# Thinning the semaphore waits of the expert-tile pipeline across the SP, PE, ACT and DVE queues

A Trainium2 kernel in raw Bass, reviewed for correctness before it was run.

## The reference

~~~python
import numpy as np
import jax
import jax.numpy as jnp
def _softmax(x, axis=-1):
    return jax.nn.softmax(x, axis=axis)
def _gelu(x):
    return jax.nn.gelu(x, approximate=True)
def _silu(x):
    return jax.nn.silu(x)
def _sigmoid(x):
    return jax.nn.sigmoid(x)
def _layernorm(x, axis=-1, eps=1e-05):
    m = jnp.mean(x, axis=axis, keepdims=True)
    v = jnp.var(x, axis=axis, keepdims=True)
    return (x - m) / jnp.sqrt(v + eps)
def _scatter_add(tgt, idx, src, axis=0):
    return tgt.at[idx].add(src)
def _segment_sum(src, seg, n):
    return jax.ops.segment_sum(src, seg, n)
kernel_name = 'mk_lm_tower_d1_tok_ids512_r4_b9d835'
def setup_inputs(seed: int=0):
    np.random.seed(seed)
    _w = jnp.asarray
    def _rec_inputs():
        import jax
        import jax.numpy as jnp
        _rk = jax.random.key(seed)
        x = jax.random.randint(jax.random.fold_in(_rk, 1), (16, 256), 0, 64, jnp.int32)
        return x
    x = _rec_inputs()
    def _L0_tok_setup():
        import jax, jax.numpy as jnp
        import numpy as np
        NGRAM_SIZES = (2, 3, 4)
        HASH_VOCAB = 25000
        EMBED_DIM = 128
        BATCH, SEQ = (8, 1024)
        def _ngram_hash_ids(byte_sequence, n):
            L = byte_sequence.shape[1] - n + 1
            h = jnp.zeros((byte_sequence.shape[0], L), dtype=jnp.int64)
            for j in range(n):
                h = (h * 64 + byte_sequence[:, j:j + L]) % HASH_VOCAB
            return h
        def _ngram_embed(byte_sequence, table, n):
            B, S = byte_sequence.shape
            ids = _ngram_hash_ids(byte_sequence, n)
            emb = table[ids]
            out = jnp.zeros((B, S, table.shape[1]), dtype=table.dtype)
            c = n // 2
            return out.at[:, c:c + emb.shape[1]].set(emb)
        key = jax.random.key(seed)
        ks = jax.random.split(key, 6)
        return {'byte_sequence': jax.random.randint(ks[0], (BATCH, SEQ), 0, 64, dtype=jnp.int64), 'emb_2': jax.random.normal(ks[1], (HASH_VOCAB, EMBED_DIM), dtype=jnp.float32), 'emb_3': jax.random.normal(ks[2], (HASH_VOCAB, EMBED_DIM), dtype=jnp.float32), 'emb_4': jax.random.normal(ks[3], (HASH_VOCAB, EMBED_DIM), dtype=jnp.float32), 'proj_w': jax.random.normal(ks[4], (EMBED_DIM, len(NGRAM_SIZES) * EMBED_DIM), dtype=jnp.float32) * 0.02, 'proj_b': jax.random.normal(ks[5], (EMBED_DIM,), dtype=jnp.float32) * 0.02}
    _L0_tok_all = _L0_tok_setup()
    _L0_tok_in = {k: v for k, v in _L0_tok_all.items() if k in ('emb_2', 'emb_3', 'emb_4', 'proj_w', 'proj_b')}
    del _L0_tok_all
    def _L0_attn_setup():
        import jax, jax.numpy as jnp
        import numpy as np
        THRE = 4.0
        EPS = 1e-05
        @jax.custom_vjp
        def spike(x):
            return jnp.floor(jnp.clip(x, 0.0, THRE) + 0.5)
        def _spike_fwd(x):
            return (spike(x), x)
        def _spike_bwd(x, g):
            return (g * ((x > 0) & (x < THRE)).astype(g.dtype),)
        spike.defvjp(_spike_fwd, _spike_bwd)
        key = jax.random.key(seed)
        k0, k1, k2 = jax.random.split(key, 3)
        B, N, C = (4, 256, 128)
        x = jax.random.normal(k0, (B, N, C), jnp.float32)
        Wqkv = jax.random.normal(k1, (3 * C, C), jnp.float32) * C ** (-0.5)
        gamma = jnp.ones((3 * C,), jnp.float32)
        beta = jnp.zeros((3 * C,), jnp.float32)
        Wproj = jax.random.normal(k2, (C, C), jnp.float32) * C ** (-0.5)
        bproj = jnp.zeros((C,), jnp.float32)
        return {'x': x, 'Wqkv': Wqkv, 'gamma': gamma, 'beta': beta, 'Wproj': Wproj, 'bproj': bproj}
    _L0_attn_all = _L0_attn_setup()
    _L0_attn_in = {k: v for k, v in _L0_attn_all.items() if k in ('Wqkv', 'gamma', 'beta', 'Wproj', 'bproj')}
    del _L0_attn_all
    def _L0_ffn_setup():
        import jax, jax.numpy as jnp
        import numpy as np
        H = 128
        I = 256
        E = 32
        K = 2
        key = jax.random.key(seed)
        ks = jax.random.split(key, 9)
        s = 0.02
        return {'hidden_states': jax.random.normal(ks[0], (2, 1024, H), dtype=jnp.float32), 'Wgate': jax.random.normal(ks[1], (H, E), dtype=jnp.float32) * s, 'bgate': jnp.zeros((E,), dtype=jnp.float32), 'Wg': jax.random.normal(ks[2], (E, H, I), dtype=jnp.float32) * s, 'bg': jnp.zeros((E, I), dtype=jnp.float32), 'Wu': jax.random.normal(ks[3], (E, H, I), dtype=jnp.float32) * s, 'bu': jnp.zeros((E, I), dtype=jnp.float32), 'Wd': jax.random.normal(ks[4], (E, I, H), dtype=jnp.float32) * s, 'bd': jnp.zeros((E, H), dtype=jnp.float32)}
    _L0_ffn_all = _L0_ffn_setup()
    _L0_ffn_in = {k: v for k, v in _L0_ffn_all.items() if k in ('Wgate', 'bgate', 'Wg', 'bg', 'Wu', 'bu', 'Wd', 'bd')}
    del _L0_ffn_all
    return {'x': x, 'L0_tok_emb_2': _L0_tok_in['emb_2'], 'L0_tok_emb_3': _L0_tok_in['emb_3'], 'L0_tok_emb_4': _L0_tok_in['emb_4'], 'L0_tok_proj_w': _L0_tok_in['proj_w'], 'L0_tok_proj_b': _L0_tok_in['proj_b'], 'L0_attn_Wqkv': _L0_attn_in['Wqkv'], 'L0_attn_gamma': _L0_attn_in['gamma'], 'L0_attn_beta': _L0_attn_in['beta'], 'L0_attn_Wproj': _L0_attn_in['Wproj'], 'L0_attn_bproj': _L0_attn_in['bproj'], 'L0_ffn_Wgate': _L0_ffn_in['Wgate'], 'L0_ffn_bgate': _L0_ffn_in['bgate'], 'L0_ffn_Wg': _L0_ffn_in['Wg'], 'L0_ffn_bg': _L0_ffn_in['bg'], 'L0_ffn_Wu': _L0_ffn_in['Wu'], 'L0_ffn_bu': _L0_ffn_in['bu'], 'L0_ffn_Wd': _L0_ffn_in['Wd'], 'L0_ffn_bd': _L0_ffn_in['bd']}
def reference(x, L0_tok_emb_2, L0_tok_emb_3, L0_tok_emb_4, L0_tok_proj_w, L0_tok_proj_b, L0_attn_Wqkv, L0_attn_gamma, L0_attn_beta, L0_attn_Wproj, L0_attn_bproj, L0_ffn_Wgate, L0_ffn_bgate, L0_ffn_Wg, L0_ffn_bg, L0_ffn_Wu, L0_ffn_bu, L0_ffn_Wd, L0_ffn_bd):
    import jax
    import jax.numpy as jnp
    def _L0_tok_ref(byte_sequence, emb_2, emb_3, emb_4, proj_w, proj_b):
        import jax, jax.numpy as jnp
        import numpy as np
        NGRAM_SIZES = (2, 3, 4)
        HASH_VOCAB = 25000
        EMBED_DIM = 128
        BATCH, SEQ = (8, 1024)
        def _ngram_hash_ids(byte_sequence, n):
            L = byte_sequence.shape[1] - n + 1
            h = jnp.zeros((byte_sequence.shape[0], L), dtype=jnp.int64)
            for j in range(n):
                h = (h * 64 + byte_sequence[:, j:j + L]) % HASH_VOCAB
            return h
        def _ngram_embed(byte_sequence, table, n):
            B, S = byte_sequence.shape
            ids = _ngram_hash_ids(byte_sequence, n)
            emb = table[ids]
            out = jnp.zeros((B, S, table.shape[1]), dtype=table.dtype)
            c = n // 2
            return out.at[:, c:c + emb.shape[1]].set(emb)
        tables = (emb_2, emb_3, emb_4)
        combined = jnp.concatenate([_ngram_embed(byte_sequence, t, n) for t, n in zip(tables, NGRAM_SIZES)], axis=-1)
        return jnp.einsum('bsk,dk->bsd', combined, proj_w) + proj_b
    def _L0_attn_ref(x, Wqkv, gamma, beta, Wproj, bproj):
        import jax, jax.numpy as jnp
        import numpy as np
        THRE = 4.0
        EPS = 1e-05
        @jax.custom_vjp
        def spike(x):
            return jnp.floor(jnp.clip(x, 0.0, THRE) + 0.5)
        def _spike_fwd(x):
            return (spike(x), x)
        def _spike_bwd(x, g):
            return (g * ((x > 0) & (x < THRE)).astype(g.dtype),)
        spike.defvjp(_spike_fwd, _spike_bwd)
        B, N, C = x.shape
        H = 8
        hd = C // H
        scale = hd ** (-0.5)
        xs = spike(x)
        qkv = jnp.einsum('bnc,dc->bnd', xs, Wqkv)
        mu = qkv.mean(axis=(0, 1))
        var = qkv.var(axis=(0, 1))
        qkv = (qkv - mu) * jax.lax.rsqrt(var + EPS) * gamma + beta
        qkv = qkv.reshape(B, N, 3, H, hd).transpose(2, 0, 3, 1, 4)
        q = spike(qkv[0])
        k = spike(qkv[1])
        v = spike(qkv[2])
        attn = jnp.einsum('bhnd,bhmd->bhnm', q, k)
        attn = spike(attn)
        out = jnp.einsum('bhnm,bhmd->bhnd', attn, v) * scale
        out = out.transpose(0, 2, 1, 3).reshape(B, N, C)
        out = spike(out)
        return jnp.einsum('bnc,dc->bnd', out, Wproj) + bproj
    def _L0_ffn_ref(hidden_states, Wgate, bgate, Wg, bg, Wu, bu, Wd, bd):
        import jax, jax.numpy as jnp
        import numpy as np
        H = 128
        I = 256
        E = 32
        K = 2
        B, S, Hs = hidden_states.shape
        x = hidden_states.reshape(-1, Hs)
        probs = jax.nn.softmax(x @ Wgate + bgate, axis=-1)
        router_w, sel = jax.lax.top_k(probs, K)
        comb = (jax.nn.one_hot(sel, E, dtype=x.dtype) * router_w[..., None]).sum(axis=1)
        def body(acc, xs):
            Wg_e, bg_e, Wu_e, bu_e, Wd_e, bd_e, w_e = xs
            h = jax.nn.silu(x @ Wg_e + bg_e) * (x @ Wu_e + bu_e)
            acc = acc + w_e[:, None] * (h @ Wd_e + bd_e)
            return (acc, None)
        acc0 = jnp.zeros_like(x)
        acc, _ = jax.lax.scan(body, acc0, (Wg, bg, Wu, bu, Wd, bd, comb.T))
        return acc.reshape(B, S, Hs)
    h = _L0_tok_ref(x, L0_tok_emb_2, L0_tok_emb_3, L0_tok_emb_4, L0_tok_proj_w, L0_tok_proj_b)
    h = h + _L0_attn_ref(_layernorm(h, axis=-1), L0_attn_Wqkv, L0_attn_gamma, L0_attn_beta, L0_attn_Wproj, L0_attn_bproj)
    h = h + _L0_ffn_ref(_layernorm(h, axis=-1), L0_ffn_Wgate, L0_ffn_bgate, L0_ffn_Wg, L0_ffn_bg, L0_ffn_Wu, L0_ffn_bu, L0_ffn_Wd, L0_ffn_bd)
    return h
_drawn_inputs = setup_inputs
def setup_inputs(seed=0):
    import zlib
    import numpy as np
    out = dict(_drawn_inputs(seed))
    spreads = {'L0_attn_gamma': (1.0, 0.2),
     'L0_attn_beta': (0.0, 0.1),
     'L0_attn_bproj': (0.0, 0.291),
     'L0_ffn_bgate': (0.0, 0.8),
     'L0_ffn_bg': (0.0, 0.8),
     'L0_ffn_bu': (0.0, 0.8),
     'L0_ffn_bd': (0.0, 0.8)}
    factors = {'L0_ffn_Wgate': 8.0, 'L0_ffn_Wg': 8.0, 'L0_ffn_Wu': 8.0, 'L0_ffn_Wd': 8.0}
    for name, (base, spread) in spreads.items():
        noise = np.random.default_rng([zlib.crc32(name.encode()), seed]).standard_normal(out[name].shape)
        drawn = base * np.exp(spread * noise) if base else spread * noise
        out[name] = jnp.asarray(drawn.astype(out[name].dtype))
    for name, factor in factors.items():
        out[name] = (out[name] * factor).astype(out[name].dtype)
    return out
~~~

## The kernel before

This version passed the check below.

Parts that the change does not touch are left out, as marked.

~~~python
from contextlib import ExitStack
import concourse.bass as bass
from concourse import mybir
F32 = mybir.dt.float32
BF16 = mybir.dt.bfloat16
I16 = mybir.dt.int16
I32 = mybir.dt.int32
U32 = mybir.dt.uint32
ALU = mybir.AluOpType
ACT = mybir.ActivationFunctionType
AX = mybir.AxisListType.X
P = 128
B, S = 16, 256
NTOK = B * S
TPB = S // P
NT = NTOK // P
C = 128
NG = 3
VOCAB = 64
HASHED = 25000
HALO = 2
EPS = 1e-5
CAP = 4.0
HALF_UP = 2.0 ** -22
NE = 32
TOPK = 2
EPR = NE // B
FF = 256
FC = FF // P
REGION = NTOK + P
ROW = C + 4
NPAIR = TOPK * NTOK
NTILE = 96
NO_PAIR = 2.0 ** 30
ROUNDS = 4
RR = 4
BIG = 1.5 * 2.0 ** 23
FG = 4
NFG = NT // FG
FILL = (1, 2, 8, 10)
KEEP = (2, 1)
def live(b, n=B):
    return not isinstance(b, int) or 0 <= b < n
def last_gather(s):
    return isinstance(s, int) and s == B - 1
def upto(b, n=B):
    return min(b, n) if isinstance(b, int) else b
def after(eng, sem, count):
    if not isinstance(count, int) or count > 0:
        eng.wait_ge(sem, count)
def hold(eng, sem, count):
    if not isinstance(count, int) or count > 0:
        eng.wait_ge(sem, count)
        eng.nop(nofuse=True)
# ... lines 55 to 62 left out
def build(nc, x, emb, proj_w, proj_b, Wqkv, gamma, beta, Wproj, bproj, Wgate, bgate,
          Wg, bg, Wu, bu, Wd, bd, out):
    ctx = ExitStack()
    with ctx:
        def sb(name, shape, dt):
            return ctx.enter_context(nc.sbuf_tensor(name, shape, dt))
        sems = {}
        def sem(name):
            if name not in sems:
                sems[name] = ctx.enter_context(nc.semaphore(name))
            return sems[name]
        regions = nc.dram_tensor("regions", [NE * REGION, ROW], F32, kind="Internal").ap()
        results = nc.dram_tensor("results", [NPAIR, C], F32, kind="Internal").ap()
# ... lines 76 to 170 left out
        GU = 2 * FF + 2 * FC
        wgu_mem = sb("wgu_mem", [P, NE * GU], F32)
        wgu = wgu_mem[:, :].rearrange("p (e n) -> p e n", n=GU)
        wd = sb("wd", [P, NE, FC, C], F32)
        bias_f = sb("bias_f", [NE, 2 * FF + C], F32)
# ... lines 176 to 192 left out
        XR = 8
        YR = 4
        WR = 4
        pair_i = sb("pair_i", [P, XR, 1], U32)
        xg = grams_mem[:, 0:XR * ROW].rearrange("p (r c) -> p r c", r=XR)
        tile_e = grams_mem[:, XR * ROW:XR * ROW + P]
        yy = row_mem[:, 0:YR * C].rearrange("p (r c) -> p r c", r=YR)
        xgT = row_mem[:, YR * C:YR * C + 2 * P].rearrange("p (r c) -> p r c", r=2)
# ... lines 201 to 206 left out
        spare = NT * NE
        wr = late[:, spare:spare + WR * GU].rearrange("p (r n) -> p r n", r=WR)
        bias_r = late[0:NE, spare:spare + C]
        bias_m = att_mem[0:NE, 2 * (spare + C):2 * (spare + C) + C]
        bank = [ctx.enter_context(nc.psum_tensor(f"bank{i}", [P, 512], F32)) for i in range(8)]
        def rows_sent(b, w):
            return 16 * TPB * TOPK * (b - w) // RR if isinstance(b, int) else 16 * TPB * TOPK // RR * (b - w)
        block = ctx.enter_context(nc.Block())
        @block.sync
        def _(sp):
            xr = x.rearrange("b (t p) -> (b t) p", p=P)
            sp.wait_ge(sem("tok_clear"), 1)
            sp.dma_start(tok_i[:, HALO:HALO + P], xr).then_inc(sem("tok_in"), 16)
            sp.dma_start(tok_i[1:NT, 0:HALO], xr[0:NT - 1, P - HALO:P]).then_inc(sem("tok_in"), 16)
            sp.dma_start(tok_i[0:NT - 1, HALO + P:], xr[1:NT, 0:2]).then_inc(sem("tok_in"), 16)
            sp.dma_start(wemb[:, :], proj_w).then_inc(sem("wemb_in"), 16)
            sp.dma_start(projb_bc[:, :], proj_b.rearrange("(a n) -> a n", a=1).to_broadcast([P, C]))\
                .then_inc(sem("projb_in"), 16)
            sp.dma_start(wqkv[:, :, :], Wqkv.rearrange("(g p) c -> p g c", p=P)).then_inc(sem("wattn_in"), 16)
            sp.dma_start(wproj[:, :], Wproj).then_inc(sem("wattn_in"), 16)
            sp.dma_start(rows7[0:3, :], gamma.rearrange("(g p) -> g p", p=P)).then_inc(sem("wattn_in"), 16)
            sp.dma_start(rows7[3:6, :], beta.rearrange("(g p) -> g p", p=P)).then_inc(sem("wattn_in"), 16)
            sp.dma_start(rows7[6:7, :], bproj.rearrange("(a p) -> a p", a=1)).then_inc(sem("wattn_in"), 16)
            sp.dma_start(wgate[:, :], Wgate).then_inc(sem("wgate_in"), 16)
            sp.dma_start(bgate_bc[:, :], bgate.rearrange("(a n) -> a n", a=1).to_broadcast([P, NE]))\
                .then_inc(sem("wgate_in"), 16)
            sp.dma_start(bias_f[:, 0:FF], bg).then_inc(sem("bias_in"), 16)
            sp.dma_start(bias_f[:, FF:2 * FF], bu).then_inc(sem("bias_in"), 16)
            sp.dma_start(bias_f[:, 2 * FF:], bd).then_inc(sem("bias_in"), 16)
            with sp.Fori(0, B) as b:
                sp.wait_ge(sem("grams_used"), b + 1)
                e = b * EPR
                sp.dma_start(wgu[:, bass.ds(e, EPR), 0:FF], Wg[bass.ds(e, EPR)].rearrange("e h i -> h e i"))\
                    .then_inc(sem("experts_in"), 16)
                sp.dma_start(wgu[:, bass.ds(e, EPR), FF:2 * FF], Wu[bass.ds(e, EPR)].rearrange("e h i -> h e i"))\
                    .then_inc(sem("experts_in"), 16)
                sp.dma_start(wd[:, bass.ds(e, EPR)], Wd[bass.ds(e, EPR)].rearrange("e (c p) h -> p e c h", p=P))\
                    .then_inc(sem("experts_in"), 16)
            sp.wait_ge(sem("pad_made"), 1)
            sp.dma_start(regions.rearrange("(e r) c -> r e c", e=NE)[0:P],
                         pad_row[:, :].rearrange("p (a c) -> p a c", a=1).to_broadcast([P, NE, ROW]))\
                .then_inc(sem("pads_in"), 16)
            sp.wait_ge(sem("map_made"), 1)
            for w in range(RR):
                sp.wait_ge(sem(f"rows_sent{w}"), 16 * TPB * TOPK * B // RR)
            def load_tile(j, u):
                start = sp.value_load(tmap[0:1, bass.ds(P + j, 1)], min_val=0, max_val=NE * REGION - P)
                after(sp, sem("x_turned"), j - XR + 1)
                after(sp, sem("pair_kept"), j - XR + 1)
                sp.dma_start(xg[:, u, :], regions[bass.ds(start, P), :]).then_inc(sem(f"x_in{u}"), 16)
            steps(sp, 0, 8, 11, XR, NTILE - 1, load_tile)
            for u in range(XR):
                sp.wait_ge(sem(f"y_sent{u}"), 16 * NTILE // XR)
            res = results.rearrange("(t p k) c -> p t k c", k=TOPK, p=P)
            for g in range(NFG):
                sp.dma_start(y_fin[:, g], res[:, g * FG:(g + 1) * FG]).then_inc(sem(f"fin_in{g}"), 16)
        @block.gpsimd
        def _(pool):
            pool.memset(tok_i[:, :], 0).then_inc(sem("tok_clear"), 1)
            pool.memset(ident[:, :], 0.0).then_inc(sem("pool_c"), 1)
            pool.memset(before[:, :], 0.0).then_inc(sem("pool_c"), 1)
            pool.memset(pad_row[:, :], 0.0).then_inc(sem("pool_c"), 1)
            pool.wait_ge(sem("pool_c"), 3)
            pool.affine_select(out=ident[:, :], in_=ident[:, :], compare_op=ALU.not_equal, fill=1.0,
                               base=0, pattern=[[-1, P]], channel_multiplier=1).then_inc(sem("ident_made"), 1)
            pool.affine_select(out=before[:, :], in_=before[:, :], compare_op=ALU.is_ge, fill=1.0,
                               base=0, pattern=[[-1, P]], channel_multiplier=1).then_inc(sem("before_made"), 1)
            pool.memset(pad_row[:, C:C + 1], NO_PAIR).then_inc(sem("pad_made"), 1)
            pool.iota(part_i[:, :], pattern=[[0, 1]], base=0, channel_multiplier=1).then_inc(sem("iotas"), 1)
            pool.iota(number[:, :], pattern=[[TOPK * P, NT]], base=0, channel_multiplier=TOPK,
                      allow_small_or_imprecise_dtypes=True).then_inc(sem("iotas"), 1)
            pool.iota(iota_e[:, :], pattern=[[1, NE]], base=0, channel_multiplier=0,
                      allow_small_or_imprecise_dtypes=True).then_inc(sem("iotas"), 1)
            pool.iota(region0[:, :], pattern=[[REGION, NE]], base=P, channel_multiplier=0,
                      allow_small_or_imprecise_dtypes=True).then_inc(sem("iotas"), 1)
            pool.wait_ge(sem("ids_made"), 1)
            def gather(b, u):
                hold(pool, sem(f"grams_in{u}"), 16 * TPB * NG * ((b - u) // 2) if isinstance(b, int)
                      else 8 * TPB * NG * (b - u))
                pool.tensor_copy(id_ring[:, u, :].rearrange("p (t n) -> p t n", n=NG),
                                 ids[:, bass.ds(b * TPB, TPB), :]).then_inc(sem("ids_staged"), 1)
                hold(pool, sem("ids_staged"), b + 1)
                hold(pool, sem("grams_used"), b - 1)
                for t in range(TPB):
                    for n in range(NG):
                        k = t * NG + n
                        pool.indirect_dma_start(grams[:, u, t, n, :], None, emb[n],
                                                bass.IndirectOffsetOnAxis(ap=id_ring[:, u, k:k + 1], axis=0))\
                            .then_inc(sem(f"grams_in{u}"), 16)
            steps(pool, 0, 2, 7, 2, B - 1, gather)
            pool.wait_ge(sem("pads_in"), 16)
            def dispatch(s, u):
                b, w = s - 3, (u - 3) % RR
                if live(b):
                    hold(pool, sem(f"rows_sent{w}"), rows_sent(b, w))
                    pool.tensor_copy(row[:, w, :, C:C + 1],
                                     number[:, bass.ds(b * TPB, TPB)].rearrange("p (t a) -> p t a", a=1))\
                        .then_inc(sem("numbered"), 1)
                b, v = s, u % 2
# ... lines 306 to 314 left out
                if live(b):
                    hold(pool, sem("top_made"), b + 1)
                    pool.tensor_copy(lg_all[:, bass.ds(b * TPB, TPB), :], lg[:, :, :]).then_inc(sem("lg_kept"), 1)
                b, w = s - 5, (u - 5) % RR
                if live(b):
                    hold(pool, sem("numbered"), b + 1)
                    hold(pool, sem("slot_made"), b + 1)
                    for i in range(TPB * TOPK):
                        pool.indirect_dma_start(
                            regions, bass.IndirectOffsetOnAxis(ap=slot[:, w, i:i + 1], axis=0),
                            row[:, w, i // TOPK, :], None).then_inc(sem(f"rows_sent{w}"), 16)
            steps(pool, 0, 5, 2, 4, B + 4, dispatch)
            def collect(j, u):
                hold(pool, sem("y_made"), j + 1)
                pool.indirect_dma_start(
                    results, bass.IndirectOffsetOnAxis(ap=pair_i[:, u, :], axis=0), yy[:, u % YR, :], None,
                    bounds_check=NPAIR - 1, oob_is_err=False).then_inc(sem(f"y_sent{u}"), 16)
            steps(pool, 0, 4, 11, XR, NTILE - 1, collect)
        @block.tensor
        def _(pe):
# ... lines 335 to 367 left out
            def embed(s, u):
                if not last_gather(s):
                    turn(s, u)
                b, v = s - 1, 1 - u
# ... lines 372 to 381 left out
                if live(b):
# ... lines 383 to 386 left out
                    for t in range(TPB):
                        last = pe.matmul(bank[7][:, 0:C + 1], xs[:, v, t, 0:C], xs[:, v, t, :],
                                         start=(isinstance(b, int) and b == 0 and t == 0),
                                         stop=(isinstance(b, int) and b == B - 1 and t == TPB - 1))
                    last.then_inc(sem("xs_turned"), 1)
                if last_gather(s):
# ... lines 393 to 429 left out
            def attend(s, u):
# ... lines 431 to 474 left out
                if live(b):
                    after(pe, sem("qk_read"), b)
                    for g in range(2):
                        for part in range(3):
                            last = pe.matmul(bank[4][:, g * S:(g + 1) * S], qkT3[:, part, g * C:(g + 1) * C],
                                             xsT[:, bass.ds(b * S, S)], start=(part == 0), stop=(part == 2))
                    last.then_inc(sem("qk_out"), 1)
                if live(s):
# ... lines 483 to 491 left out
                                             att[:, v, 2 * c + g // 2, g % 2, par, :],
                                             start=(i == 0), stop=(i == 3))
                    last.then_inc(sem("attended"), 1)
                b, w = s - 3, (u - 3) % RR
                if live(b):
                    pe.wait_ge(sem("row_made"), b + 1)
                    after(pe, sem("logits_made"), b)
                    after(pe, sem("slot_read"), b - 1)
                    for t in range(TPB):
                        last = pe.transpose(bank[7][:, t * P:(t + 1) * P], row[:, w, t, 0:C], ident[:, :])
                    last.then_inc(sem("x2_turned"), 1)
                if live(s):
                    scores(s, u % 2, 3)
                b = s + 1
                if live(b):
                    after(pe, sem("v_read"), b)
                    after(pe, sem("h2_made"), b - 2)
                    for t in range(TPB):
                        for part in range(3):
                            pe.matmul(bank[5][:, t * C:(t + 1) * C], xsT[:, bass.ds(b * S + t * P, P)],
                                      vT3[:, part, :], start=(part == 0), stop=False)
                        last = pe.matmul(bank[5][:, t * C:(t + 1) * C], onesb[0:3, :], bv3[:, :], start=False, stop=True)
                    last.then_inc(sem("v_out"), 1)
            steps(pe, -1, 5, 2, 4, B + 4, attend)
            pe.wait_ge(sem("total_made"), 1)
            pe.matmul(bank[0][:, 0:NE], onesb[:, :], total[:, :], start=True, stop=True).then_inc(sem("counted"), 1)
            pe.wait_ge(sem("map_cols"), 1)
            for i in range(2):
                pe.matmul(bank[1][0:1, i * P:(i + 1) * P], mapf[:, i:i + 1], ident[:, :], start=True, stop=True)
            pe.matmul(bank[1][:, 2 * P:3 * P], mapf[:, 0:1].to_broadcast([P, P]), ident[:, :], start=True, stop=True)\
                .then_inc(sem("map_turned"), 1)
            pe.wait_ge(sem("map_made"), 1)
            pe.wait_ge(sem("bias3_made"), 1)
            pe.wait_ge(sem("experts_in"), 16 * 3 * B)
            pe.wait_ge(sem("slot_read"), B)
            def expert_tile(j, u):
                if live(j, NTILE):
                    pe.wait_ge(sem("xgT_made"), j + 1)
                    pe.wait_ge(sem("weights_staged"), j + 1)
                    after(pe, sem("hh_made"), j - 1)
                    for c in range(2 * FC):
                        last = pe.matmul(bank[u % 2][:, c * P:(c + 1) * P], wr[:, u % WR, c * P:(c + 1) * P],
                                         xgT[:, u % 2, :], start=True, stop=True)
                    last.then_inc(sem("gu_out"), 1)
                i = j - 2
                if live(i, NTILE):
                    w = u % 2
                    e = pe.value_load(tmap[0:1, bass.ds(i, 1)], min_val=0, max_val=NE - 1)
                    pe.wait_ge(sem("hh_made"), i + 1)
                    after(pe, sem("y_made"), i - 1)
                    yb = bank[6 + w]
                    pe.matmul(yb[:, 0:C], sel3[:, bass.ds(e, 1)].to_broadcast([3 * NE, P]),
                              bias3[:, :], start=True, stop=False)
                    for c in range(FC):
                        last = pe.matmul(yb[:, 0:C], hhT[:, w, c * P:(c + 1) * P],
                                         wd[:, bass.ds(e, 1), c, :].rearrange("p a n -> p (a n)"),
                                         start=False, stop=(c == FC - 1))
                    last.then_inc(sem("y_out"), 1)
                i = j + 2
                if live(i, NTILE):
                    w = (u + 2) % XR
                    pe.wait_ge(sem(f"x_in{w}"), 16 * (i // XR + 1) if isinstance(i, int) else 2 * (i - w) + 16)
                    after(pe, sem("xgT_made"), i - 1)
                    pe.transpose(bank[2 + w % 2][:, 0:P], xg[:, w, 0:C], ident[:, :]).then_inc(sem("x_turned"), 1)
            steps(pe, -2, 3, 11, XR, NTILE + 1, expert_tile)
        @block.scalar
        def _(act):
            act.wait_ge(sem("cols_made"), 1)
            def turn(s, u):
                b, v = s, u
                if live(b):
                    act.wait_ge(sem("grams_used"), b + 1)
                    after(act, sem("projected"), b - 1)
                    act.activation(gramsT[:, v, 2, 2:S - 1], bank[2 * v + 1][:, 2:S - 1], ACT.Copy)\
                        .then_inc(sem("gramsT_b"), 1)
            def embed(s, u):
                if not last_gather(s):
                    turn(s, u)
                b, v = s - 1, 1 - u
                if live(b):
                    act.wait_ge(sem("stats_made"), b + 1)
                    act.activation(sd[:, v, :], mv[:, v, :, 1], ACT.Sqrt, bias=eps[:, :]).then_inc(sem("sd_made"), 1)
                    act.wait_ge(sem("nmr_made"), b + 1)
                    after(act, sem("xs_made"), b - 1)
                    for t in range(TPB):
                        last = act.activation(xi[:, v, t, :],
                                              h_all[:, bass.ds(b * TPB + t, 1), :].rearrange("p a c -> p (a c)"),
                                              ACT.Relu, scale=rstd[:, v, t:t + 1], bias=nmr[:, v, t:t + 1])
                    last.then_inc(sem("xi_made"), 1)
                b = s - 2
                if live(b):
                    act.wait_ge(sem("xs_turned"), b + 1)
                    act.activation(xsT[:, bass.ds(b * S, S)], bank[6][:, 0:S // 2].bitcast(BF16), ACT.Copy)\
                        .then_inc(sem("xsT_made"), 1)
                if last_gather(s):
                    turn(s, u)
            steps(act, 0, 4, 5, 2, B + 1, embed)
            act.wait_ge(sem("bn_var"), 1)
            act.activation(bn_sd[:, :], muvar[:, 1, :], ACT.Sqrt, bias=eps[:, :]).then_inc(sem("bn_sd"), 1)
            act.wait_ge(sem("bn_made"), 1)
            def att_upper(b, v, q):
                act.wait_ge(sem("scored1"), 4 * b + (q + 1))
# ... lines 594 to 597 left out
            def attend(s, u):
# ... lines 599 to 612 left out
                if live(b):
                    act.wait_ge(sem("nmr2_made"), b + 1)
                    after(act, sem(f"rows_sent{w}"), rows_sent(b, w))
                    for t in range(TPB):
                        last = act.activation(row[:, w, t, 0:C],
                                              h_all[:, bass.ds(b * TPB + t, 1), :].rearrange("p a c -> p (a c)"),
                                              ACT.Identity, scale=rstd[:, v, t:t + 1], bias=nmr[:, v, t:t + 1])
                    last.then_inc(sem("row_made"), 1)
                b, v = s + 1, (u + 1) % 2
                if live(b):
                    act.wait_ge(sem("qk_out"), b + 1)
                    after(act, sem("qk_made"), b - 1)
                    act.activation(qi[:, v, :], bank[4][:, 0:S], ACT.Relu, scale=bn_a[:, 0:1], bias=bn_bh[:, 0:1])
                    act.activation(ki[:, v, :], bank[4][:, S:2 * S], ACT.Relu, scale=bn_a[:, 1:2], bias=bn_bh[:, 1:2])\
                        .then_inc(sem("qk_read"), 1)
                if live(s):
                    att_upper(s, u % 2, 2)
                if live(s):
                    att_upper(s, u % 2, 3)
                b = s - 3
                if live(b):
                    act.wait_ge(sem("x2_turned"), b + 1)
                    after(act, sem("routed"), b)
                    act.activation(x2T[:, :], bank[7][:, 0:S], ACT.Copy).then_inc(sem("x2T_made"), 1)
                b, v = s - 1, (u - 1) % 2
                if live(b):
                    act.wait_ge(sem("attended"), b + 1)
                    act.wait_ge(sem("o_bias_made"), b + 1)
                    after(act, sem("oT_made"), b - 1)
                    act.activation(oi[:, v, :], bank[6][:, 0:S], ACT.Identity, scale=o_scale[:, :], bias=o_bias[:, v:v + 1])\
                        .then_inc(sem("o_read"), 1)
            steps(act, -1, 5, 2, 4, B + 2, attend)
            act.wait_ge(sem("shifted"), 1)
            act.activation(e_all[:, :, :], e_all[:, :, :], ACT.Exp)
            act.activation(e2[:, :], e2[:, :], ACT.Exp).then_inc(sem("exps_made"), 1)
            act.wait_ge(sem("map_made"), 1)
            act.wait_ge(sem("experts_in"), 16 * 3 * B)
            act.wait_ge(sem("biases_made"), 1)
            def expert_tile(j, u):
                if live(j + 2, NTILE):
                    e = act.value_load(tmap[0:1, bass.ds(j + 2, 1)], min_val=0, max_val=NE - 1)
                i = j + 2
                if live(i, NTILE):
                    after(act, sem("hh_made"), i - WR + 1)
                    act.activation(wr[:, (u + 2) % WR, :], wgu[:, bass.ds(e, 1), :].rearrange("p a n -> p (a n)"),
                                   ACT.Copy).then_inc(sem("weights_staged"), 1)
                if live(j, NTILE):
                    act.wait_ge(sem("gu_out"), j + 1)
                    after(act, sem("hh_made"), j - 1)
                    for c in range(FC):
                        last = act.activation(sg[:, u % 2, c * P:(c + 1) * P], bank[u % 2][:, c * P:(c + 1) * P],
                                              ACT.Silu, bias=wr[:, u % WR, 2 * FF + c:2 * FF + c + 1])
                    last.then_inc(sem("silu_made"), 1)
            steps(act, -2, 4, 11, XR, NTILE - 1, expert_tile)
            o = out.rearrange("b (t p) c -> p (b t) c", p=P)
            for g in range(NFG):
                act.wait_ge(sem("fin_made"), g + 1)
                act.dma_start(o[:, g * FG:(g + 1) * FG, :], h_all[:, g * FG:(g + 1) * FG, :]).then_inc(sem("out_written"), 16)
            act.wait_ge(sem("out_written"), 16 * NFG)
        @block.vector
        def _(dve):
            chained = [0]
            def chain(ins):
                chained[0] += 1
                ins.then_inc(sem("dve_chain"), 1)
                dve.wait_ge(sem("dve_chain"), chained[0])
            dve.memset(onesb[:, :], 1.0)
            dve.memset(onesf[:, :], 1.0)
            dve.memset(eps[:, :], EPS)
            dve.memset(four[:, :], CAP)
            dve.memset(gramsT[:, :, :, :], 0.0)
            dve.memset(xs[:, :, :, :], 1.0)
            dve.memset(veo[:, :, :, :, :], 0.0)
            dve.memset(row[:, :, :, :], 0.0)
            dve.memset(seen[:, :, :, :], 0.0)
            chain(dve.memset(picks[:, :, :, :], 0.0))
            dve.wait_ge(sem("tok_in"), 48)
            chain(dve.tensor_copy(tok_f[:, :], tok_i[:, :]))
            def push(dst, h, j):
                n = dst.shape[-1]
                t, q = h_t[:, 0:n], h_q[:, 0, 0:n]
                token = tok_f[:, HALO + P + j - n:HALO + P + j]
                chain(dve.scalar_tensor_tensor(out=t, in0=h, scalar=float(VOCAB), in1=token, op0=ALU.mult, op1=ALU.add))
                chain(dve.tensor_scalar(q, t, 1.0 / HASHED, BIG, ALU.mult, ALU.add))
                chain(dve.tensor_scalar(q, q, -BIG, -float(HASHED), ALU.add, ALU.mult))
                chain(dve.tensor_tensor(dst, t, q, ALU.add))
            push(hsh[:, 0, :], tok_f[:, HALO - 2:HALO - 2 + P + 1], 0)
            push(hsh[:, 1, :], hsh[:, 0, :], 1)
            push(hsh[:, 2, 1:], hsh[:, 1, 0:P], 1)
            chain(dve.tensor_scalar(h_q[:, :, 1:], hsh[:, :, 1:], 0.0, float(HASHED), ALU.is_lt, ALU.mult))
            chain(dve.tensor_tensor(hsh[:, :, 1:], hsh[:, :, 1:], h_q[:, :, 1:], ALU.add))
            dve.sem_inc(sem("hashed"), 1)
            dve.wait_ge(sem("ids_turned"), 1)
# ... lines 706 to 738 left out
            dve.wait_ge(sem("bias_turned"), 1)
            dve.tensor_copy(wgu[:, :, 2 * FF:].rearrange("p e c -> p c e"),
                            bank[4][:, P:P + 2 * FC * NE].rearrange("p (c e) -> p c e", e=NE)).then_inc(sem("biases_made"), 1)
            dve.sem_inc(sem("setup_done"), 1)
# ... lines 743 to 761 left out
            def embed(s, u):
                b, v = s - 2, u
                if live(b):
                    dve.wait_ge(sem("xi_made"), b + 1)
                    after(dve, sem("xs_turned"), b - 1)
                    dve.tensor_scalar(xs[:, v, :, 0:C], xi[:, v], CAP, None, ALU.min).then_inc(sem("xs_made"), 1)
                if not last_gather(s):
                    turn(s, u)
                b, v = s - 1, 1 - u
                if live(b):
                    dve.wait_ge(sem("projected"), b + 1)
                    hb = h_all[:, bass.ds(b * TPB, TPB), :]
                    dve.tensor_tensor(hb, bank[4 + v][:, 0:S].rearrange("p (t c) -> p t c", c=C),
                                      projb_bc[:, :].rearrange("p (a c) -> p a c", a=1).to_broadcast([P, TPB, C]),
                                      ALU.add).then_inc(sem("h_made"), 1)
                    hold(dve, sem("h_made"), b + 1)
                    for t in range(TPB):
                        last = dve.bn_stats(st[:, v, t, :], h_all[:, bass.ds(b * TPB + t, 1), :].rearrange("p a c -> p (a c)"))
                    last.then_inc(sem("halves_made"), 1)
                    hold(dve, sem("halves_made"), b + 1)
# ... lines 782 to 823 left out
            def attend(s, u):
# ... lines 825 to 883 left out
                if live(b):
                    dve.wait_ge(sem("proj_out"), b + 1)
                    hb = h_all[:, bass.ds(b * TPB, TPB), :]
                    dve.tensor_tensor(hb, bank[5][:, 0:S].rearrange("p (t c) -> p t c", c=C), hb, ALU.add)\
                        .then_inc(sem("h2_made"), 1)
# ... lines 889 to 903 left out
                if live(b):
                    hold(dve, sem("h2_made"), b + 1)
                    for t in range(TPB):
                        last = dve.bn_stats(st[:, v, t, :], h_all[:, bass.ds(b * TPB + t, 1), :].rearrange("p a c -> p (a c)"))
                    last.then_inc(sem("halves2_made"), 1)
                b, v = s - 4, (u - 4) % 2
# ... lines 910 to 948 left out
            chain(dve.scalar_tensor_tensor(out=origin[:, :], in0=prev_t[:, :], scalar=float(P), in1=count[:, :],
                                           op0=ALU.mult, op1=ALU.add))
            chain(dve.scalar_tensor_tensor(out=origin[:, :], in0=region0[:, :], scalar=-float(P), in1=origin[:, :],
                                           op0=ALU.add, op1=ALU.add))
            chain(dve.tensor_scalar(passed[:, :], upto_t[:, :], part_f[:, 0:1], None, ALU.is_le))
            chain(dve.tensor_reduce(mapc[:, 0:1], passed[:, :], AX, ALU.add))
            chain(dve.tensor_scalar(owner[:, :], iota_e[:, :], mapc[:, 0:1], None, ALU.is_equal))
            chain(dve.tensor_tensor(owner[:, :], owner[:, :], origin[:, :], ALU.mult))
            chain(dve.tensor_reduce(mapc[:, 1:2], owner[:, :], AX, ALU.add))
            chain(dve.scalar_tensor_tensor(out=mapf[:, 1:2], in0=part_f[:, :], scalar=-float(P), in1=mapc[:, 1:2],
                                           op0=ALU.mult, op1=ALU.add))
            chain(dve.tensor_scalar(mapf[:, 1:2], mapf[:, 1:2], 0.0, None, ALU.max))
            chain(dve.tensor_scalar(mapf[:, 0:1], mapc[:, 0:1], float(NE - 1), None, ALU.min))
            dve.sem_inc(sem("map_cols"), 1)
            dve.wait_ge(sem("map_turned"), 1)
            dve.tensor_copy(tmap[:, :], bank[1][0:1, 0:2 * P]).then_inc(sem("map_made"), 1)
            chain(dve.tensor_copy(tile_e, bank[1][:, 2 * P:3 * P]))
            def sent(i, u):
                return 16 * (i // XR + 1) if isinstance(i, int) else 2 * (i - u) + 16
            def expert_tile(j, u):
                if isinstance(j, int) and j == 1:
                    dve.wait_ge(sem("exps_made"), 1)
                    chain(dve.tensor_reduce(den[:, :], e_all[:, :, :], AX, ALU.add))
                    chain(dve.reciprocal(w12[:, 0, :], den[:, :]))
                    chain(dve.tensor_tensor(w12[:, 1, :], w12[:, 0, :], e2[:, :], ALU.mult))
                i = j - 1
                if live(i, NTILE):
                    w = (u - 1) % 2
                    dve.wait_ge(sem("silu_made"), i + 1)
                    after(dve, sem("y_out"), i - 1)
                    for c in range(FC):
                        last = dve.scalar_tensor_tensor(out=hhT[:, w, c * P:(c + 1) * P],
                                                        in0=bank[w][:, FF + c * P:FF + (c + 1) * P],
                                                        scalar=wr[:, (u - 1) % WR, 2 * FF + FC + c:2 * FF + FC + c + 1],
                                                        in1=sg[:, w, c * P:(c + 1) * P], op0=ALU.add, op1=ALU.mult)
                    last.then_inc(sem("hh_made"), 1)
                i = j - 3
                if live(i, NTILE):
                    w = (u - 3) % YR
                    dve.wait_ge(sem("y_out"), i + 1)
                    q = (u - 3 - YR) % XR
                    after(dve, sem(f"y_sent{q}"), sent(i - YR, q))
                    dve.tensor_copy(yy[:, w, :], bank[6 + w % 2][:, 0:C]).then_inc(sem("y_made"), 1)
                i = j + 1
                if live(i, NTILE):
                    w = (u + 1) % XR
                    dve.wait_ge(sem("x_turned"), i + 1)
                    after(dve, sem("gu_out"), i - 1)
                    dve.tensor_copy(xgT[:, w % 2, :], bank[2 + w % 2][:, 0:P]).then_inc(sem("xgT_made"), 1)
                    after(dve, sem(f"y_sent{w}"), sent(i - XR, w))
                    dve.scalar_tensor_tensor(out=pair_i[:, w, :], in0=xg[:, w, C + 1:C + 2], scalar=tile_e[:, bass.ds(i, 1)],
                                             in1=xg[:, w, C:C + 1], op0=ALU.not_equal, op1=ALU.add)\
                        .then_inc(sem("pair_kept"), 1)
            steps(dve, -1, 5, 11, XR, NTILE + 2, expert_tile)
            for g in range(NFG):
                dve.wait_ge(sem(f"fin_in{g}"), 16)
                for k in range(TOPK):
                    for t in range(FG):
                        tt = g * FG + t
                        last = dve.scalar_tensor_tensor(out=h_all[:, tt, :], in0=y_fin[:, g, t, k, :],
                                                        scalar=w12[:, k, tt:tt + 1], in1=h_all[:, tt, :],
                                                        op0=ALU.mult, op1=ALU.add)
                    last.then_inc(sem("fin_part"), 1)
                    dve.wait_ge(sem("fin_part"), TOPK * g + k + 1)
                dve.sem_inc(sem("fin_made"), 1)
_INS = ['x', 'L0_tok_emb_2', 'L0_tok_emb_3', 'L0_tok_emb_4', 'L0_tok_proj_w', 'L0_tok_proj_b', 'L0_attn_Wqkv',
        'L0_attn_gamma', 'L0_attn_beta', 'L0_attn_Wproj', 'L0_attn_bproj', 'L0_ffn_Wgate', 'L0_ffn_bgate',
        'L0_ffn_Wg', 'L0_ffn_bg', 'L0_ffn_Wu', 'L0_ffn_bu', 'L0_ffn_Wd', 'L0_ffn_bd']
def kernel(**inputs):
    import numpy as _np
    import concourse.bacc as _bacc
    from concourse import mybir as _mybir
    from concourse.bass_utils import run_bass_kernel_spmd as _run
    nc = _bacc.Bacc("TRN2", target_bir_lowering=False, num_devices=1)
    arrays, aps = {}, {}
    for name in _INS:
        a = _np.ascontiguousarray(inputs[name])
        arrays[f"in_{name}"] = a
        aps[name] = nc.dram_tensor(f"in_{name}", a.shape, _mybir.dt.from_np(a.dtype), kind="ExternalInput").ap()
    out = nc.dram_tensor("out_h", (B, S, C), F32, kind="ExternalOutput").ap()
    a = [aps[n] for n in _INS]
    build(nc, a[0], a[1:4], *a[4:], out)
    r = _run(nc, [arrays], core_ids=[0])
    return r.results[0]["out_h"]
~~~

## The change

The expert phase runs 96 tiles through a software pipeline over five queues, with every hand-over guarded by an explicit semaphore wait. This version removes waits whose ordering already follows from another wait plus the in-order execution of an engine, and keeps direct waits where the pipeline fills or drains. On ACT, the weight staging for tile j+2 moves behind the Silu of tile j, so that the wait on `gu_out` also covers reuse of the weight ring. The aim is less waiting per tile with unchanged results.

~~~diff
--- before.py
+++ after.py
@@ -250,9 +250,8 @@
             for w in range(RR):
                 sp.wait_ge(sem(f"rows_sent{w}"), 16 * TPB * TOPK * B // RR)
             def load_tile(j, u):
                 start = sp.value_load(tmap[0:1, bass.ds(P + j, 1)], min_val=0, max_val=NE * REGION - P)
-                after(sp, sem("x_turned"), j - XR + 1)
                 after(sp, sem("pair_kept"), j - XR + 1)
                 sp.dma_start(xg[:, u, :], regions[bass.ds(start, P), :]).then_inc(sem(f"x_in{u}"), 16)
             steps(sp, 0, 8, 11, XR, NTILE - 1, load_tile)
             for u in range(XR):
@@ -527,19 +526,18 @@
             def expert_tile(j, u):
                 if live(j, NTILE):
                     pe.wait_ge(sem("xgT_made"), j + 1)
                     pe.wait_ge(sem("weights_staged"), j + 1)
-                    after(pe, sem("hh_made"), j - 1)
                     for c in range(2 * FC):
                         last = pe.matmul(bank[u % 2][:, c * P:(c + 1) * P], wr[:, u % WR, c * P:(c + 1) * P],
                                          xgT[:, u % 2, :], start=True, stop=True)
                     last.then_inc(sem("gu_out"), 1)
                 i = j - 2
                 if live(i, NTILE):
                     w = u % 2
                     e = pe.value_load(tmap[0:1, bass.ds(i, 1)], min_val=0, max_val=NE - 1)
-                    pe.wait_ge(sem("hh_made"), i + 1)
-                    after(pe, sem("y_made"), i - 1)
+                    if isinstance(j, int) and not live(j, NTILE):
+                        pe.wait_ge(sem("hh_made"), i + 1)
                     yb = bank[6 + w]
                     pe.matmul(yb[:, 0:C], sel3[:, bass.ds(e, 1)].to_broadcast([3 * NE, P]),
                               bias3[:, :], start=True, stop=False)
                     for c in range(FC):
@@ -550,9 +548,8 @@
                 i = j + 2
                 if live(i, NTILE):
                     w = (u + 2) % XR
                     pe.wait_ge(sem(f"x_in{w}"), 16 * (i // XR + 1) if isinstance(i, int) else 2 * (i - w) + 16)
-                    after(pe, sem("xgT_made"), i - 1)
                     pe.transpose(bank[2 + w % 2][:, 0:P], xg[:, w, 0:C], ident[:, :]).then_inc(sem("x_turned"), 1)
             steps(pe, -2, 3, 11, XR, NTILE + 1, expert_tile)
         @block.scalar
         def _(act):
@@ -650,20 +647,20 @@
             act.wait_ge(sem("biases_made"), 1)
             def expert_tile(j, u):
                 if live(j + 2, NTILE):
                     e = act.value_load(tmap[0:1, bass.ds(j + 2, 1)], min_val=0, max_val=NE - 1)
-                i = j + 2
-                if live(i, NTILE):
-                    after(act, sem("hh_made"), i - WR + 1)
-                    act.activation(wr[:, (u + 2) % WR, :], wgu[:, bass.ds(e, 1), :].rearrange("p a n -> p (a n)"),
-                                   ACT.Copy).then_inc(sem("weights_staged"), 1)
                 if live(j, NTILE):
                     act.wait_ge(sem("gu_out"), j + 1)
-                    after(act, sem("hh_made"), j - 1)
                     for c in range(FC):
                         last = act.activation(sg[:, u % 2, c * P:(c + 1) * P], bank[u % 2][:, c * P:(c + 1) * P],
                                               ACT.Silu, bias=wr[:, u % WR, 2 * FF + c:2 * FF + c + 1])
                     last.then_inc(sem("silu_made"), 1)
+                i = j + 2
+                if live(i, NTILE):
+                    if not live(j, NTILE) or isinstance(j, int):
+                        after(act, sem("hh_made"), i - WR + 1)
+                    act.activation(wr[:, (u + 2) % WR, :], wgu[:, bass.ds(e, 1), :].rearrange("p a n -> p (a n)"),
+                                   ACT.Copy).then_inc(sem("weights_staged"), 1)
             steps(act, -2, 4, 11, XR, NTILE - 1, expert_tile)
             o = out.rearrange("b (t p) c -> p (b t) c", p=P)
             for g in range(NFG):
                 act.wait_ge(sem("fin_made"), g + 1)
@@ -984,19 +981,18 @@
                     last.then_inc(sem("hh_made"), 1)
                 i = j - 3
                 if live(i, NTILE):
                     w = (u - 3) % YR
-                    dve.wait_ge(sem("y_out"), i + 1)
+                    if not live(j - 1, NTILE):
+                        dve.wait_ge(sem("y_out"), i + 1)
                     q = (u - 3 - YR) % XR
                     after(dve, sem(f"y_sent{q}"), sent(i - YR, q))
                     dve.tensor_copy(yy[:, w, :], bank[6 + w % 2][:, 0:C]).then_inc(sem("y_made"), 1)
                 i = j + 1
                 if live(i, NTILE):
                     w = (u + 1) % XR
                     dve.wait_ge(sem("x_turned"), i + 1)
-                    after(dve, sem("gu_out"), i - 1)
                     dve.tensor_copy(xgT[:, w % 2, :], bank[2 + w % 2][:, 0:P]).then_inc(sem("xgT_made"), 1)
-                    after(dve, sem(f"y_sent{w}"), sent(i - XR, w))
                     dve.scalar_tensor_tensor(out=pair_i[:, w, :], in0=xg[:, w, C + 1:C + 2], scalar=tile_e[:, bass.ds(i, 1)],
                                              in1=xg[:, w, C:C + 1], op0=ALU.not_equal, op1=ALU.add)\
                         .then_inc(sem("pair_kept"), 1)
             steps(dve, -1, 5, 11, XR, NTILE + 2, expert_tile)
~~~

## The check

The check is the build for the chip, then a run in the instruction-level simulator with its race detector on. The run must end, and the outputs must be finite and agree with the reference within bounds. The ways it can end:

A. it passes
B. a data race: two accesses to the same memory (SBUF, PSUM or DRAM) that nothing orders, a PSUM bank conflict among them
C. a semaphore race: a wait that different increments can meet, or an increment or clear that is not ordered with a wait and can change what the wait sees
D. deadlock or hang: instructions wait on each other for ever, whether the build finds the cycle, the simulator stops, or the run times out
E. NaN or inf turns up in an output or on the way
F. wrong values: finite, but they differ from the reference by more than the check allows
G. a read of memory that was never written or still holds another tile's data, or an access out of bounds
H. the build refuses the kernel: no space, an operand or instruction that the hardware rules do not allow, or a check of the builder such as low-precision accumulation
I. the chip stops the program with an error

## The review, before the run

The left-out `steps` helper is read from its call sites: peeled integer steps, a runtime loop, then peeled integer steps. The PE loop covers j = 3..90 with tail 91..97. The DVE loop covers 5..92 with tail 93..98. ACT's tail is 92..95.

The order inside DVE step j carries most of the argument: hh(j-1), then the yy copy of tile j-3, then xgT(j+1). Hence `xgT_made >= j+1` on PE means hh(j-2) and yy(j-4) have both finished.

**Removed waits that are still covered**
- `xg` reuse by SP: `pair_kept >= j-7` follows DVE's `x_turned` wait for tile j-8, so the transpose has finished reading.
- `bank[j%2]` rewritten by gu(j): `xgT_made >= j+1` implies hh(j-2), which itself waited for silu(j-2).
- `sg` reuse by silu(j): `gu_out >= j+1` leads back through gu(j) and xgT(j) to hh(j-2).
- `wr` slot for tile i in the loop: silu(i-2) waited for gu(i-2), which followed xgT(i-2) and therefore hh(i-4). Integer steps keep the direct wait.
- `xgT[i%2]`: hh(i-2) comes earlier in the same DVE step, and its `silu_made` wait implies gu(i-2).
- `bank[2 + w % 2]`: gu(j) waits `xgT_made >= j+1`, which equals the removed count i-1 for i = j+2.
- `pair_i`: the yy copy in the same step waits on the same semaphore and count, since q = (u-7)%8 = w and i-4-YR = i-XR.
- yy reading y(j-3): hh(j-1) waits `after(dve, sem("y_out"), i - 1)`, which is y_out >= j-2. Steps 97 and 98 wait directly.
- y(j-2) reading `hhT`: gu(j) covers it while j is live. Steps 96 and 97 keep `pe.wait_ge(sem("hh_made"), i + 1)`.

No new wait cycle appears. ACT stages tiles 0 and 1 in steps -2 and -1. After that wr(j) needs only gu(j-2). Increment totals are unchanged, and each of these compute semaphores has one producer. Shapes, dtypes, initialisation and arithmetic are untouched.

**Least trusted place: PE's drain, reuse of `bank[6 + w]`**
The old `after(pe, sem("y_made"), i - 1)` protected y(i) from overwriting the bank that the yy copy of i-2 was still reading. For live j, `xgT_made >= j+1` replaces it, because yy(j-4) precedes xgT(j). At j = 96 and 97 there is no gu and so no `xgT_made` wait. Only the `hh_made` wait remains.

At j = 96, i = 94 and w = 0, so PE writes `bank[6][:, 0:C]` with `start=True`. Its wait is `hh_made >= 95`, meaning hh(94) in DVE step 95. The copy of tile 92 out of bank 6 is in that same DVE step but **after** hh(94). PE's last `xgT_made` wait, 96 at j = 95, covers DVE only through step 94, whose copy is tile 91. The `weights_staged` wait adds nothing later.

So `dve.tensor_copy(yy[:, w, :], bank[6 + w % 2][:, 0:C])` for tile 92 and the down matmul for tile 94 have no ordering path. Both become runnable when hh(94) completes. The copy may lag further, since it first waits `y_sent0 >= 192` for the scatter of tile 88.

At j = 97 the pattern repeats: y(95) writes bank 7 after hh(95), while the copy of tile 93 follows hh(95) in DVE step 96.

This is a PSUM write against an unordered read of the same columns. The Trainium skill's page "PSUM — Partial Sum Buffer" says such same-bank overlap by two engines is an error rather than something the hardware arbitrates. The race detector should report it. Without a detector, tiles 92 and 93 could send out their successors' partial sums. The tail needed the `y_made >= i-1` wait kept beside `hh_made`.

Chances: A 7%, B 86%, C 2%, D 1%, E 0.5%, F 2%, G 0.5%, H 0.5%, I 0.5%.

Forecast: B

## The result

The version failed with a data race.

~~~text
PsumBankConflict: PSUM bank conflict (core 0): PE WRITE(bank6) and the earlier DVE READ(bank6) both use PSUM bank 6, partitions 0-31, and nothing orders them: the earlier instruction is DVE instruction #1244 and engine PE is only synchronized with DVE instructions through #1243. Two engines may not access one 2048-byte PSUM bank within the same 32-partition quadrant at the same time, reads included and whether or not their bytes overlap (here partitions 0-127 on DVE and 0-127 on PE): the bank is one single-ported RAM per partition and the hardware does not arbitrate. On trn2 the NEFF runs to completion and NRT reports TRAINIUM_NC_ERROR_TYPE_PSUM_COLLISION (NRT_EXEC_COMPLETED_WITH_ERR, code 1004), a colliding read can return corrupted data and a colliding Activation or DVE write is mostly dropped; measured for every pairing of a PE write, an Activation read or write and a DVE read or write in one block, clean across quadrants and across banks. Order the two with a semaphore wait, or put them on different banks. (neuron-cc's scheduler fences such pairs, in a pass concourse does not run; Tile serializes the accesses to each PSUM bank.)
Prior Instruction I-5862 : DVE TensorCopy wait:S[y_sent0]>=192 out=[dt.float32@row_mem_set:[[1056, 128], [1, 128]]] in=[dt.float32@bank6_set:[[512, 128], [1, 128]]]  update:S[y_made]++1
Current Instruction I-3231 :  PE Matmult out=[dt.float32@bank6_set:[[512, 128], [1, 128]]] in=[dt.bfloat16@bias3_set:[[128, 96], [1, 128]], dt.bfloat16@sel3_set:R[PE_tmp_3229][[32, 96], [0, 128]]] start_tensor_calc=True stop_tensor_calc=False tile_size=(128, 128) tile_position=(0, 0) 
~~~

## The repair

A later version passed the same check. Against the failing version:

~~~diff
--- before.py
+++ after.py
@@ -531,18 +531,19 @@
                         last = pe.matmul(bank[u % 2][:, c * P:(c + 1) * P], wr[:, u % WR, c * P:(c + 1) * P],
                                          xgT[:, u % 2, :], start=True, stop=True)
                     last.then_inc(sem("gu_out"), 1)
                 i = j - 2
                 if live(i, NTILE):
                     w = u % 2
                     e = pe.value_load(tmap[0:1, bass.ds(i, 1)], min_val=0, max_val=NE - 1)
                     if isinstance(j, int) and not live(j, NTILE):
                         pe.wait_ge(sem("hh_made"), i + 1)
+                        pe.wait_ge(sem("y_made"), i - 1)
                     yb = bank[6 + w]
                     pe.matmul(yb[:, 0:C], sel3[:, bass.ds(e, 1)].to_broadcast([3 * NE, P]),
                               bias3[:, :], start=True, stop=False)
                     for c in range(FC):
                         last = pe.matmul(yb[:, 0:C], hhT[:, w, c * P:(c + 1) * P],
                                          wd[:, bass.ds(e, 1), c, :].rearrange("p a n -> p (a n)"),
                                          start=False, stop=(c == FC - 1))
                     last.then_inc(sem("y_out"), 1)
                 i = j + 2
~~~

## Why

The fault is on the PE queue, in the two drain trips where the down projection still runs but no gate/up matmul does. The change removed `after(pe, sem("y_made"), i - 1)`. That wait had kept `yb = bank[6 + w]` from being rewritten while DVE still copied the previous tile of that bank into `yy`.

While tile j is live, another wait replaces it. `pe.wait_ge(sem("xgT_made"), j + 1)` is met only after DVE has copied xgT(j) in its step j-1. The `yy` copy of tile j-4 comes earlier in that same step. PE then writes y(j-2) into the bank that tile j-4 used, so the order holds.

At j = 96 and 97 `live(j, NTILE)` is false and PE makes no `xgT_made` wait. Only `pe.wait_ge(sem("hh_made"), i + 1)` is left.
- At j = 96, i is 94 and the bank is 6.
- The wait is `hh_made >= 95`, met when DVE finishes hh(94) in its step 95.
- In that step the `yy` copy of tile 92, out of bank 6, comes after hh(94).
- PE's last `xgT_made` wait, 96 at j = 95, reaches only DVE's step 94, whose copy is tile 91.

The message agrees. The earlier instruction is a DVE TensorCopy out of bank6 with `wait:S[y_sent0]>=192` and `S[y_made]++1`. `sent(i - YR, q)` with q = 0 gives 192 only for i - 4 = 88, so the copy is tile 92's. The PE matmul reads `bias3` and `sel3`, which makes it the first matmul of a down projection. The next one into bank 6 after tile 92's is y(94). "DVE instruction #1244" against "through #1243" fits a PE synchronised up to hh(94) and not to the instruction after it.

The repair adds one line to the drain branch: `pe.wait_ge(sem("y_made"), i - 1)`. For i = 94 it waits for 93. The copies of tiles 0 to 92 make exactly 93 increments, and the last of them is the read that conflicted. For i = 95 it waits for 94, which is the copy of tile 93 out of bank 7. The count is raised by the reading instruction itself, so this is a cure and does not merely quiet the check. It closes no cycle: copy 92 stands behind hh(94) in its queue and depends on y(92) and on the scatter of tile 88, none of which needs y(94). The loop trips stay without the wait, as `xgT_made` covers them.

Nothing else differs between the failing and the passing version. The other removals in the change therefore have nothing to do with the fault: in `load_tile`, on ACT, on DVE, and PE's `hh_made` and `xgT_made` waits. So does the move of the weight staging behind Silu. The passing run keeps all of them.

The failing run does not show the matching conflict on bank 7 at j = 97: its printed message names one conflict, on bank 6. That one rests on the same count. The run also does not show what values would have been written without the detector. The trip bounds are read from the `steps` calls, since the helper's body is left out.

## On a chip

Yes, if the two accesses overlap in time, which nothing shown here measures. The Trainium skill's page "PSUM — Partial Sum Buffer" reports that a TensorE write and a VectorE read of one bank and quadrant at once raise `PSUM_COLLISION` with status 1004 and that the colliding read mostly gets wrong data. From the code, even without overlap, if PE overtakes the copy, tile 92's rows could receive tile 94's partial sums.

## The review in hindsight

The review was right in letter, place and trip. The deciding step was to ask of each removed wait which other wait now carries it, and then whether that wait still runs in the drain: "At j = 96 and 97 there is no gu and so no `xgT_made` wait."

It then compared positions within one DVE step. `hh_made >= 95` is signalled by hh(94), and the copy of tile 92 comes after it. The message later showed the same one-instruction gap. The review also found the copy's own wait, `y_sent0 >= 192`, which the message prints.

It named the missing `y_made >= i-1` wait in the tail, which is the line the repair adds. The removals it called covered all remain in the version that passed. The bank 7 case at j = 97 remains a deduction; no run above shows it. No real flaw stands out.

## What to carry to other kernels

When a wait is removed because another one implies it, check that the other wait executes on every trip, the fill and drain trips included. A stage that outlives its neighbour in a software pipeline loses the ordering that the neighbour's waits supplied. A semaphore wait does not by itself cover what the producer queue does after the increment, so look at whether the access to be protected stands before or after that increment in the same step. When a PSUM bank is reused, check on every trip that the rewrite is ordered after each instruction that reads the bank.
